# A change to a kernel

A Trainium2 kernel in Tile. Each change is traced through the code before it is run; then its result is given, and at the end why.

## The inputs

From the reference program:

~~~python
kernel_name = 'mk_hybrid_d2_jaxref_r8_0173d2'
~~~

The reference program's inputs, by name, type and shape:

~~~text
L0_attn_a_u: float32 [8, 512, 128]
L0_attn_a_a_params: float32 [64]
L0_attn_a_B_w: float32 [128, 128]
L0_attn_a_C_w: float32 [128, 128]
L0_attn_a_D: float32 [128]
L0_attn_b_Wq: float32 [4, 128, 128]
L0_attn_b_bq: float32 [4, 128]
L0_attn_b_Wk: float32 [4, 128, 128]
L0_attn_b_bk: float32 [4, 128]
L0_attn_b_Wv: float32 [4, 128, 128]
L0_attn_b_bv: float32 [4, 128]
L0_attn_b_Wo: float32 [4, 128, 128]
L0_attn_b_bo: float32 [4, 128]
L0_attn_b_W1: float32 [4, 128, 512]
L0_attn_b_b1: float32 [4, 512]
L0_attn_b_W2: float32 [4, 512, 128]
L0_attn_b_b2: float32 [4, 128]
L0_attn_b_ln1_s: float32 [4, 128]
L0_attn_b_ln1_b: float32 [4, 128]
L0_attn_b_ln2_s: float32 [4, 128]
L0_attn_b_ln2_b: float32 [4, 128]
L0_attn_b_lnf_s: float32 [128]
L0_attn_b_lnf_b: float32 [128]
L0_ffn_W1: float32 [512, 128]
L0_ffn_b1: float32 [512]
L0_ffn_W2: float32 [128, 512]
L0_ffn_b2: float32 [128]
L0_ffn_scale: float32 []
L1_attn_a_ln1_g: float32 [128]
L1_attn_a_ln1_b: float32 [128]
L1_attn_a_Wqkv: float32 [128, 384]
L1_attn_a_bqkv: float32 [384]
L1_attn_a_Wo: float32 [128, 128]
L1_attn_a_bo: float32 [128]
L1_attn_a_ln2_g: float32 [128]
L1_attn_a_ln2_b: float32 [128]
L1_attn_a_W1: float32 [128, 512]
L1_attn_a_b1: float32 [512]
L1_attn_a_W2: float32 [512, 128]
L1_attn_a_b2: float32 [128]
L1_attn_b_up_w: float32 [256, 128]
L1_attn_b_gate_w: float32 [256, 128]
L1_attn_b_conv_w: float32 [256, 4]
L1_attn_b_conv_b: float32 [256]
L1_attn_b_q_w: float32 [64, 256]
L1_attn_b_k_w: float32 [64, 256]
L1_attn_b_g_w: float32 [64, 256]
L1_attn_b_g_b: float32 [64]
L1_attn_b_tau_w: float32 [64, 256]
L1_attn_b_tau_b: float32 [64]
L1_attn_b_ig_w1: float32 [16, 256]
L1_attn_b_ig_w2: float32 [256, 16]
L1_attn_b_ig_b2: float32 [256]
L1_attn_b_residual_weight: float32 [256]
L1_attn_b_norm_weight: float32 [256]
L1_attn_b_down_w: float32 [128, 256]
L1_ffn_norm_scale: float32 [128]
L1_ffn_w_router: float32 [8, 128]
L1_ffn_w_up: float32 [8, 704, 128]
L1_ffn_w_down: float32 [8, 128, 352]
~~~

## The kernel

This version passes the check below. Parts that the changes do not touch are left out, as marked.

~~~python
import itertools
import math
from contextlib import ExitStack, contextmanager
import numpy as np
import concourse.bass as bass
import concourse.tile as tile
from concourse import mybir
from concourse._compat import with_exitstack
F32 = mybir.dt.float32
I32 = mybir.dt.int32
AF = mybir.ActivationFunctionType
ALU = mybir.AluOpType
AX = mybir.AxisListType
PSUM = bass.MemoryType.PSUM
SYNC = mybir.DependencyInfo(mybir.DependencyClass.Sync, mybir.DependencyReason.DATA)
P = 128
B = 8
S = 512
D = 128
NT = S // P
HALVES = 2
ATTENTION_BOUND = 60.0
TILES = (2 * B * S // HALVES + 8 * (P - 1)) // P
def braid(steps, width=2, lag=4):
    steps, live = iter(steps), []
    more = True
# ... lines 27 to 32 left out
        for one in list(live):
# ... lines 34 to 46 left out
        if i.engine in engines:
# ... lines 48 to 50 left out
def numpy_rearrange(a, pattern, sizes):
# ... lines 52 to 64 left out
    left, right = (parse(side) for side in pattern.split("->"))
    assert left[0] == right[0] == ["p"]
    left, right = left[1:], right[1:]
# ... lines 68 to 76 left out
class Place:
    def __init__(self, shape, real=None, banks=None, name=""):
        self.shape, self.real, self.banks, self.name = shape, real, banks, name
        self.uses = []
        self.ops, self.by_op = [], {}
        self.bank = None
class Ref:
    def __init__(self, place, steps=(), rows=None, idx=None):
        self.place, self.steps = place, steps
        self.rows = rows or (0, place.shape[0])
        self.idx = np.arange(math.prod(place.shape[1:])).reshape(place.shape[1:]) if idx is None else idx
# ... lines 88 to 90 left out
    def _then(self, step, rows=None, idx=None):
# ... lines 92 to 96 left out
        rows = (self.rows[0] + a, self.rows[0] + b)
        idx = self.idx[key[1:]] if len(key) > 1 else self.idx
        return self._then(lambda ap: ap[key], rows, idx)
    def rearrange(self, pattern, **sizes):
        return self._then(lambda ap: ap.rearrange(pattern, **sizes), None, numpy_rearrange(self.idx, pattern, sizes))
# ... lines 102 to 120 left out
class Face:
    def __init__(self, flow, engine):
        self.flow, self.engine = flow, engine
# ... lines 124 to 128 left out
class Flow:
# ... lines 130 to 136 left out
    def __init__(self, tc):
        self.tc, self.nc = tc, tc.nc
        self.ops, self.by_op = [], {}
        self.thread, self.age, self.worked = None, 0.0, {None: 0.0}
        for engine in ("tensor", "vector", "scalar", "gpsimd", "sync"):
            setattr(self, engine, Face(self, engine))
# ... lines 143 to 145 left out
    def have(self, tile):
        return Ref(Place(list(tile.shape), tile))
    def ps(self, shape, banks="a"):
        n = math.prod(shape[1:])
        ref = Ref(Place([P, 512], banks=banks))
        return shaped(ref[0 : shape[0], 0:n], shape[1:])
# ... lines 152 to 162 left out
    def several(self, engine, cost, calls):
        outs = [args[0] for _, args, _ in calls]
        ins = [v for _, args, kw in calls for v in (*args[1:], *kw.values()) if isinstance(v, Ref)]
        host = getattr(self.nc, engine)
        def emit():
            real = lambda v: v.real() if isinstance(v, Ref) else v
            for method, args, kw in calls:
                getattr(host, method)(*[real(v) for v in args], **{n: real(v) for n, v in kw.items()})
        return self.op([(engine, cost, emit, None)], ins, outs)
# ... lines 172 to 179 left out
        for refs, write in ((ins, False), (outs, True)):
# ... lines 181 to 215 left out
        for at in range(0, n, step):
# ... lines 217 to 222 left out
        return next((self.SETS[v] for v in (*args, *kw.values()) if isinstance(v, AF) and v in self.SETS), None)
# ... lines 224 to 263 left out
    def run(self, banks, reserve=1):
# ... lines 265 to 292 left out
        def room(o):
            at, taken = 0.0, []
            for g in o.groups:
                if g.bank is not None:
                    continue
                some = needs[g]
# ... lines 299 to 313 left out
        while len(order) < len(ops):
# ... lines 315 to 364 left out
            waiting = [x.rank for some in cands.values() for x in some]
# ... lines 366 to 370 left out
    def _outside(self, place):
# ... lines 372 to 375 left out
        seen, out, todo = set(), set(), list(inside)
# ... lines 377 to 393 left out
class Net:
    def __init__(self, ctx, tc, drams, offsets):
        self.tc, self.nc = tc, tc.nc
        self.drams, self.offsets = drams, offsets
        self.const = ctx.enter_context(tc.tile_pool(name="const", bufs=1))
        self.bufs = {}
        self.turn = 0
        self.turn_of = 0
        self.x = self.const.tile([P, B * NT, D], F32, name="x")
        self.packs = {}
    @contextmanager
    def banks(self, **bufs):
        before = self.bufs
        with self.tc.tile_pool(name="psum", bufs=2, space=PSUM, reuse_waits="tile") as self.psum:
# ... lines 408 to 410 left out
    def ps(self, shape, tag="a"):
        tag = tag if tag in self.bufs else "a"
        return self.psum.tile(shape, F32, tag=tag, name=f"ps_{tag}", bufs=self.bufs[tag])
# ... lines 414 to 420 left out
        for at in range(0, n, step):
            (queue or self.nc.sync).dma_start(t[:, at : at + step], dram[:, at : at + step])
        fields = {}
        for key, (at, shape) in self.offsets[name].items():
# ... lines 425 to 443 left out
    def norm(self, src, dst, n=NT, split=False):
        self.norm_end(src, dst, self.norm_start(src, n), split)
    def norm_start(self, src, n=NT):
# ... lines 447 to 449 left out
        rs = self.small.tile([P, n], F32, name="ln_rs")
# ... lines 451 to 455 left out
    def norm_end(self, src, dst, found, split=False):
        nc = self.nc
        mv, rs = found
# ... lines 459 to 471 left out
    def flip(self, src, dst, scale=None, bias=None, tag="b"):
        nc = self.nc
        pt = self.ps([P, NT, P], tag)
        for t in range(NT):
            nc.tensor.transpose(pt[:, t, :], src[:, t, :], self.ident)
        flat = pt.rearrange("p t d -> p (t d)")
# ... lines 478 to 493 left out
def mlp_up(k, pool, ht, w1, b1, func):
    nc = k.nc
    g = pool.tile([P, 4, S], F32, name="mlp_g")
    for c in range(4):
        ph = k.ps([P, S])
# ... lines 499 to 501 left out
def mlp_down(k, g, w2):
    nc = k.nc
    py = k.ps([P, NT, D], "c")
# ... lines 505 to 510 left out
def project(k, at, w, bias=None, tag="c"):
    nc = k.nc
    py = k.ps([P, NT, D], tag)
# ... lines 514 to 518 left out
class Lane:
    def __init__(self, base):
        self.base, self.words, self.at = base, base.shape[1], 0
    def take(self, *shape, at=None):
        n = math.prod(shape)
        at = self.at if at is None else at
        assert at + n <= self.words, (at, n, self.words)
        self.at = max(self.at, at + n)
        return shaped(self.base[:, at : at + n], shape)
class LnBits:
    def __init__(self, lane):
        self.st, self.mv = lane.take(NT, 6), lane.take(NT, 2)
        self.rs, self.nm = lane.take(NT), lane.take(NT)
# ... lines 532 to 538 left out
def f_normal(k, f, src, dst, bits, first=0, by=None):
    rs, nm = by or (bits.rs, bits.nm)
# ... lines 541 to 546 left out
def f_copy(f, out, in_):
    f.either(("scalar", "copy", (out, in_), {}), ("vector", "tensor_copy", (out, in_), {}))
def f_flip(k, f, src, dst):
    pt = f.ps([P, NT, P])
# ... lines 551 to 553 left out
class EncLane:
    WORDS = 3968
    def __init__(self, base):
        self.lane = lane = Lane(base)
        self.xe, self.hn, self.ht = lane.take(NT, D), lane.take(NT, D), lane.take(S)
        at = lane.at
        self.km, self.kp = lane.take(NT, D), lane.take(NT, D)
        self.qm, self.qp = lane.take(S), lane.take(S)
        self.g = lane.take(4, S, at=at)
        self.gs, self.kv = lane.take(D), lane.take(D + 16)
        self.att, self.at = lane.take(S, at=at), lane.take(NT, D, at=at + 512)
        self.den = lane.take(NT, 16)
        self.bits = LnBits(lane)
def encoder_fold(k, f, w, lane, late):
    L, H = 4, 16
# ... lines 569 to 599 left out
def encoder_steps(k, f, b, lane, w, wv, row):
    H, DK, L = 16, 8, 4
# ... lines 602 to 606 left out
    for l in range(L):
# ... lines 608 to 627 left out
        for u in range(2):
            pn = f.ps([P, 2, D + H])
# ... lines 630 to 650 left out
        for c in range(4):
            ph = f.ps([P, S])
# ... lines 653 to 657 left out
        py = f.ps([P, NT, D])
# ... lines 659 to 669 left out
class FrontLane:
    WORDS = 4136
    def __init__(self, base):
        lane = Lane(base)
        self.z, self.zt = lane.take(NT, D), lane.take(S)
        at = lane.at
        self.w1, self.w2 = lane.take(4, D), lane.take(4, D)
        self.g = lane.take(4, S)
        self.t1, self.t2, self.v, self.vc, self.vs, self.zd = (
            lane.take(S, at=at + 512 * j) for j in range(6)
        )
        self.bits = LnBits(lane)
def rotate_tables(k, f, w, lane, late):
# ... lines 683 to 685 left out
    sq = lane.take(2)
# ... lines 687 to 695 left out
    both = late.take(2, S)
# ... lines 697 to 720 left out
def rotate_steps(k, f, b, lane, tables):
# ... lines 722 to 725 left out
    f.gpsimd.tensor_tensor(n.zd.rearrange("p (t d) -> p t d", d=D), n.z, k.row["D"][:, None, :].to_broadcast([P, NT, D]), ALU.mult)
# ... lines 727 to 736 left out
    py = f.ps([P, NT, D])
    for t in range(NT):
        at = slice(t * P, (t + 1) * P)
# ... lines 740 to 742 left out
def lora_steps(k, f, b, lane, w, pair):
# ... lines 744 to 766 left out
    for c in range(4):
        ph = f.ps([P, S])
        f.tensor.matmul(ph, n.w1[:, c, :], n.zt, start=True, stop=True)
        f.scalar.activation(n.g[:, c, :], ph, AF.Gelu, bias=k.col["f_b1"][:, c : c + 1])
    py = f.ps([P, NT, D])
# ... lines 772 to 775 left out
class CausalLane:
    WORDS = 1024 + 4096 + 1024 + 2048 + 2 * 60 + 2 * B + 40
    def __init__(self, base):
        lane = Lane(base)
        self.rot = [lane.take(S), lane.take(S)]
        at = lane.at
        self.pr = [lane.take(4, S) for i in range(2)]
        self.qm, self.strips = lane.take(2, S), lane.take(NT, 16, 32)
        self.hn, self.ht = lane.take(NT, D, at=at), lane.take(S, at=at + 512)
        self.ra, self.rb = lane.take(S, at=at + 1024), lane.take(S, at=at + 1536)
        self.od = [lane.take(S, at=at + 2048 + 512 * i) for i in range(2)]
        self.rows = lane.take(12, D, at=at)
        self.bits = [(LnBits(lane), lane.take(NT), lane.take(NT)) for i in range(2)]
        self.top = lane.take(2, B)
        self.den = [lane.take(4 * NT, 2, 1) for i in range(2)]
# ... lines 791 to 796 left out
    fold0, cs, rows = att.rows[:, 0, :], att.rows[:, 1:3, :], att.rows[:, 3:12, :]
# ... lines 798 to 804 left out
    for to, at, n in jobs:
# ... lines 806 to 809 left out
        row = rows[0:1, at : at + n, :].rearrange("p a b -> p (a b)")
        f.vector.scalar_tensor_tensor(to[0:1, :], row, c, to[0:1, :], ALU.mult, ALU.add)
def causal_steps(k, f, b, w, att, lane, saved):
    x = f.have_x(b)
    bits, rs, nm = att.bits[b % 2]
# ... lines 815 to 832 left out
        add = (att.rot[i], att.ra, att.rb, ALU.add)
# ... lines 834 to 846 left out
        for i, u, at in cells:
# ... lines 848 to 863 left out
    def ended(p):
        od = att.od[p]
        f_copy(f, od, po[p])
        pt = f.ps([P, NT, P])
# ... lines 868 to 876 left out
    for p in range(2):
# ... lines 878 to 890 left out
        ):
# ... lines 892 to 910 left out
            pr = att.pr[turn % 2]
# ... lines 912 to 914 left out
            for _, _, at in cells:
                v = pr[:, :, at : at + P]
                f.gpsimd.affine_select(
# ... lines 918 to 922 left out
                    base=0,
                    channel_multiplier=-1,
                )
            waiting.append((cells, pr))
# ... lines 927 to 937 left out
    add = (x, x, z, ALU.add)
# ... lines 939 to 944 left out
    for c in range(4):
        ph = f.ps([P, S])
        f.tensor.matmul(ph, w["w1"][:, c * P : (c + 1) * P], lane.zt, start=True, stop=True)
        f.scalar.activation(lane.g[:, c, :], ph, AF.Gelu)
    py = f.ps([P, NT, D])
# ... lines 950 to 963 left out
def causal_general(k):
    nc, tc = k.nc, k.tc
    w = k.packs["l"]
    col, row = k.col, k.row
    H, DK = 16, 8
    with ExitStack() as stack:
        one = stack.enter_context(tc.tile_pool(name="cau1", bufs=1))
# ... lines 971 to 977 left out
            ht = k.work.tile([P, S], F32, name="zt")
# ... lines 979 to 997 left out
        for b in range(B):
# ... lines 999 to 1001 left out
            for t in range(NT):
# ... lines 1003 to 1005 left out
                for h in range(H):
# ... lines 1007 to 1018 left out
                    pr = pool.tile([P, 2, S], F32, name="pr", bufs=6)[:, 0, :]
# ... lines 1020 to 1022 left out
                    pt = k.ps([P, NT, P])
# ... lines 1024 to 1057 left out
            ht = k.work.tile([P, S], F32, name="zt")
# ... lines 1059 to 1064 left out
        braid((after(b) for b in range(B)), lag=3)
def moe_block(k, out=None):
    nc, tc = k.nc, k.tc
    w = k.packs["m"]
    E, HID, ROW = 8, 352, 1088
# ... lines 1070 to 1072 left out
    with ExitStack() as stack:
        pool = stack.enter_context(tc.tile_pool(name="moe", bufs=2))
        p3 = stack.enter_context(tc.tile_pool(name="moe3", bufs=3))
        def route(half):
            xs = k.slots_in[half]
            xn = pool.tile([P, n, D], F32, name="xn")
            ps = k.ps([P, n, E], "b")
            for q in range(seqs):
# ... lines 1081 to 1084 left out
                rs = k.small.tile([P, NT], F32, name="m_rs")
                sq = k.work.tile([P, NT, D], F32, name="hn")
# ... lines 1087 to 1091 left out
                xt = k.work.tile([P, S], F32, name="zt")
# ... lines 1093 to 1100 left out
            def wide(i):
# ... lines 1102 to 1116 left out
            flat = hot.rearrange("p t e -> p (t e)")
            pre, tot = k.ps([P, n, E], "c"), k.ps([P, n, E], "c")
            nc.tensor.matmul(pre, w["before"], flat, start=True, stop=True)
# ... lines 1120 to 1174 left out
            ex = pool.tile([1, TILES], F32, name="rex")
# ... lines 1176 to 1195 left out
        def experts(half, off, scattered):
            xs, ys = k.slots_in[half], k.slots_out[half]
            for first in range(0, TILES, 4):
# ... lines 1199 to 1201 left out
                got = nc.sync.dma_start(xr[:, 0:m, :], xs[rows].rearrange("(t p) d -> p t d", p=P))
                for one in scattered:
                    tc.add_manual_dep(got.ins, one.name, SYNC, reason="any of them may write here")
                pt = k.ps([P, 4, P], "b")
# ... lines 1206 to 1209 left out
                yr = p3.tile([P, 4, D], F32, name="yr")
                for j in range(m):
# ... lines 1212 to 1225 left out
                    pt = k.ps([P, 3, P], "b")
# ... lines 1227 to 1232 left out
                    py = k.ps([P, D], "c")
# ... lines 1234 to 1281 left out
def gated_general(k):
# ... lines 1283 to 1286 left out
    DI, K, C = 256, 64, 64
    NC = S // C
    with tc.tile_pool(name="gen1", bufs=1) as one, tc.tile_pool(name="gen", bufs=2) as pool:
# ... lines 1290 to 1292 left out
        low = [one.tile([17, S], F32, name=f"low{i}") for i in range(2)]
# ... lines 1294 to 1297 left out
        for pair in range(B // 2):
            zts, shs, sgs = [], [], []
            vt = pool.tile([P, NC, DI], F32, name="vt", bufs=1)
            for hb in range(2):
                b = 2 * pair + hb
                z = k.zin(b)
                zt = pool.tile([P, S], F32, name="gzt")
# ... lines 1305 to 1367 left out
            pt = keyed(3, "a")
# ... lines 1369 to 1392 left out
            pn = k.ps([P, S], "b")
# ... lines 1394 to 1405 left out
            for lev in range(7):
                if lev:
# ... lines 1408 to 1418 left out
                    left = right = xl
                else:
                    left, right = kn, qs
# ... lines 1422 to 1465 left out
            for hb in range(2):
                b = 2 * pair + hb
                rows = slice(64 * hb, 64 * hb + 64)
                xg = pool.tile([P, 2, S], F32, name="xg")
                x2 = pool.tile([P, 2, S], F32, name="x2")
                for vc in range(2):
                    vs = slice(vc * P, (vc + 1) * P)
                    po = k.ps([P, S])
                    for c in range(NC):
                        at = slice(c * C, (c + 1) * C)
# ... lines 1476 to 1478 left out
                    nc.vector.scalar_tensor_tensor(
                        xg[:, vc, :], shs[hb][:, vc, :], col["g_rw"][:, vc : vc + 1], po, ALU.mult, ALU.add
                    )
                    nc.vector.tensor_tensor(xg[:, vc, :], xg[:, vc, :], sgs[hb][:, vc, :], ALU.mult)
                    nc.scalar.activation(x2[:, vc, :], xg[:, vc, :], AF.Square)
                py, pz = k.ps([P, NT, D], "c"), k.ps([P, NT], "b")
                for t in range(NT):
                    at = slice(t * P, (t + 1) * P)
                    for vc in range(2):
                        nc.tensor.matmul(
                            py[:, t, :], xg[:, vc, at], down[:, vc, :], start=(vc == 0), stop=(vc == 1)
                        )
                    for vc in range(2):
                        nc.tensor.matmul(
                            pz[:, t : t + 1], x2[:, vc, at], ones, start=(vc == 0), stop=(vc == 1)
                        )
                rs = k.small.tile([P, NT], F32, name="g_rs")
                k.rsqrt(rs, pz, NT, 1e-5, 1.0 / DI)
                for t in range(NT):
                    xt = k.x[:, b * NT + t, :]
                    nc.vector.scalar_tensor_tensor(xt, py[:, t, :], rs[:, t : t + 1], xt, ALU.mult, ALU.add)
class MoeLane:
    N = HALVES * NT
    WORDS = 0
    def __init__(self, base, ints):
        n, e = B // HALVES * NT, 8
        lane = Lane(base)
        self.r, self.by = lane.take(8, n, e), lane.take(3, e, n)
        self.high = lane.take(2 * n, TILES, at=0)
# ... lines 1508 to 1514 stand in the diff
        self.saves, self.gathers, self.puts, self.loads, self.written = [], [], [], [], []
# ... lines 1516 to 1522 stand in the diff
        self.xn, self.y, self.low = xn, y, low
        self.zt = [lane.take(S) for i in range(2)]
# ... lines 1525 to 1536 stand in the diff
        ("vector", "tensor_scalar", (out, in_, by, None, ALU.mult), {}),
    )
def moe_ready(k, f, box):
    for g in box.g:
        f.gpsimd.memset(g, 0.0)
def moe_enter(k, f, w, b, h, box):
    E = 8
    q = b % (B // HALVES)
    x = f.have_x(b)
    bits, both, up = h.bits[q]
    nm = bits.rs
# ... lines 1548 to 1553 left out
    flat = both.rearrange("p a t -> p (a t)")
    f.gpsimd.tensor_tensor(flat, flat, k.mhalf[:, : 2 * NT], ALU.pow)
    one, rs = both[:, 0, :], both[:, 1, :]
    v.scalar_tensor_tensor(nm, bits.mv[:, :, 0], -1.0, rs, ALU.mult, ALU.mult)
    v.tensor_scalar(up, one, 1.0, None, ALU.add)
    v.scalar_tensor_tensor(bits.nm, bits.mv[:, :, 0], -1.0, one, ALU.mult, ALU.mult)
    xn = box.next("xn")
    f_normal(k, f, x, xn, bits, 0, (rs, nm))
    rows = k.rows_in[b // (B // HALVES)][q * S : (q + 1) * S].rearrange("(t p) d -> p t d", p=P)
    h.saves.append(f.op([("scalar", 0.45, lambda: k.nc.scalar.dma_start(rows, xn.real()), None)], [xn], [], after=h.gathers, lag=2.6))
    for t in range(NT):
        args = (x[:, t, :], x[:, t, :])
        f.either(
            ("scalar", "activation", (*args, AF.Identity), dict(scale=up[:, t : t + 1], bias=bits.nm[:, t : t + 1])),
            ("vector", "tensor_scalar", (*args, up[:, t : t + 1], bits.nm[:, t : t + 1], ALU.mult, ALU.add), {}),
        )
    pt, zt = f.ps([P, NT, P]), box.next("zt")
# ... lines 1571 to 1579 stand in the diff
    BIG_SCORE = 1.0e30
    n = B // HALVES * NT
    tc, nc = k.tc, k.nc
    s, e, key, hot1, s2, hot2, hot, at = (h.r[:, i] for i in range(8))
    m, q, c, off = h.m, h.q, h.c, h.off
    v = f.vector
    def wide(i):
        return m[:, i, :, None].to_broadcast([P, n, E])
    rev = w["rev"][:, None, :].to_broadcast([P, n, E])
    v.tensor_reduce(m[:, 0, :], s, AX.X, ALU.max)
    v.tensor_tensor(key, s, wide(0), ALU.is_equal)
    v.tensor_tensor(key, key, rev, ALU.mult)
    v.tensor_reduce(m[:, 3, :], key, AX.X, ALU.max)
    v.tensor_tensor(hot1, key, wide(3), ALU.is_equal)
    v.scalar_tensor_tensor(s2, hot1, -BIG_SCORE, s, ALU.mult, ALU.add)
    v.tensor_reduce(m[:, 4, :], s2, AX.X, ALU.max)
    v.tensor_tensor(key, s2, wide(4), ALU.is_equal)
    v.tensor_tensor(key, key, rev, ALU.mult)
    v.tensor_reduce(m[:, 5, :], key, AX.X, ALU.max)
    v.tensor_tensor(hot2, key, wide(5), ALU.is_equal)
    v.tensor_tensor(hot, hot1, hot2, ALU.add)
    flat = hot.rearrange("p t e -> p (t e)")
    both = f.ps([P, 2, n, E])
    pre, tot = both[:, 0], both[:, 1]
    f.tensor.matmul(pre, w["before"], flat, start=True, stop=True)
    f.tensor.matmul(tot, k.all1, flat, start=True, stop=True)
# ... lines 1606 to 1617 left out
    steps = w["iota"][:, None, 0:n].to_broadcast([P, E, n])
    v.tensor_scalar(q[:, 3, :], run[:, :, n - 1], 1.0 / P, None, ALU.mult)
    v.tensor_tensor(h.full, q[:, 3, :, None].to_broadcast([P, E, n]), steps, ALU.is_gt)
    v.tensor_reduce(q[:, 0, :], h.full, AX.X, ALU.add)
    v.tensor_tensor_scan(q[:, 1, :], k.all1[:, 0:E], q[:, 0, :], 0.0, ALU.mult, ALU.add)
    v.tensor_tensor(q[:, 2, :], q[:, 1, :], q[:, 0, :], ALU.subtract)
    v.tensor_tensor(run, run, num, ALU.subtract)
    v.scalar_tensor_tensor(
        at,
        q[:, 2, None, :].to_broadcast([P, n, E]),
# ... lines 1628 to 1633 left out
    for i, hot_i in enumerate((hot1, hot2)):
        v.tensor_tensor(key, hot_i, at, ALU.mult)
        v.tensor_reduce(m[:, 6 + i, :], key, AX.X, ALU.add)
    v.tensor_scalar(m[:, 6:8, :], m[:, 6:8, :], float(TILES * P - 1), None, ALU.min)
    v.tensor_tensor(
        h.own[0:1],
        w["iota"][0:1, 0:TILES, None].to_broadcast([1, TILES, E]),
        q[0:1, 1, None, :].to_broadcast([1, TILES, E]),
        ALU.is_ge,
    )
    v.tensor_reduce(h.ex[0:1], h.own[0:1], AX.X, ALU.add)
    v.tensor_scalar(h.ex[0:1], h.ex[0:1], float(E - 1), float(ROW), ALU.min, ALU.mult)
    v.tensor_copy(off, h.ex[0:1])
    v.tensor_tensor(e, s, wide(0), ALU.subtract)
# ... lines 1648 to 1650 left out
    v.tensor_tensor(e, e, wide(2), ALU.mult)
    for i, hot_i in enumerate((hot1, hot2)):
# ... lines 1653 to 1660 left out
    v.tensor_tensor(
        h.high,
        hi[:, :, None].to_broadcast([P, 2 * n, TILES]),
        w["iota"][:, None, 0:TILES].to_broadcast([P, 2 * n, TILES]),
# ... lines 1665 to 1671 stand in the diff
            low,
            lo[:, at : at + 4, None].to_broadcast([P, 4, P]),
            w["iota"][:, None, :].to_broadcast([P, 4, P]),
            ALU.is_equal,
# ... lines 1676 to 1687 stand in the diff
    v.scalar_tensor_tensor(spare, spare, float(2 * n * P), h.src, ALU.add, ALU.mult)
    v.tensor_tensor(spare, spare, pt, ALU.add)
    v.tensor_copy(h.put, spare)
    v.tensor_scalar(h.src, pt, 0.5, -0.75, ALU.mult, ALU.add)
    v.tensor_scalar(h.src, h.src, WHOLE, None, ALU.add)
    v.tensor_scalar(h.src, h.src, -WHOLE, 0.0, ALU.add, ALU.max)
    v.tensor_copy(h.get, h.src)
WHOLE = 1.5 * 2.0**23
def moe_experts(k, f, w, half, h, box):
    HID, ROW, E = 352, 1088, 8
    nc, tc = k.nc, k.tc
    xs, ys, off = k.rows_in[half], k.rows_out[half], h.off
    before, saved, h.gathers, h.puts, h.saves = h.loads, h.saves, [], [], []
# ... lines 1701 to 1710 left out
    def put(y, i):
        def emit():
# ... lines 1713 to 1718 left out
            if written:
                tc.declare_no_dep(made.ins, group=group, reason="no two of them write the same row")
# ... lines 1721 to 1724 left out
    def wide(i, held, pg, pv, xt, experts):
        def emit():
            o = held[i] = nc.values_load(
# ... lines 1728 to 1730 left out
                max_val=(E - 1) * ROW,
# ... lines 1732 to 1751 left out
    for first in range(0, TILES, 4):
        m = min(4, TILES - first)
        xr, xt, yr = box.next("xr"), box.next("xt"), box.next("yr")
# ... lines 1755 to 1759 left out
        pt, py = f.ps([P, 4, P]), f.ps([P, 4, D])
# ... lines 1761 to 1763 left out
        for j in range(m):
            i = first + j
            g, gt = box.next("g"), box.next("gt")
            pg, pv = f.ps([P, HID]), f.ps([P, HID])
            f.op([("tensor", 1.27, wide(i, held, pg, pv, xt[:, j, :], experts), None)], [xt[:, j, :], off, experts], [pg, pv])
# ... lines 1769 to 1771 left out
            pt = f.ps([P, 3, P])
            for q in range(3):
                f.tensor.transpose(pt[:, q, :], g[:, q * P : (q + 1) * P], k.ident)
            f_copy(f, gt, pt)
            f.op([("tensor", 0.68, deep(i, held, py[:, j, :], gt, experts), None)], [gt, experts], [py[:, j, :]])
        if first + m < TILES:
            scaled(f, yr[:, 0:m, :], py[:, 0:m, :], 0.5)
        for j in range(m):
            i = first + j
            if first + m == TILES:
                scaled(f, yr[:, j, :], py[:, j, :], 0.5)
            h.puts.append(
                f.op(
                    [("gpsimd", 1.26, put(yr[:, j, :], i), None)],
                    [yr[:, j, :], h.put[:, i : i + 1]],
# ... lines 1787 to 1791 left out
def moe_combine(k, f, half, h, ys_in, out=None):
    nc, tc = k.nc, k.tc
    c, written, h.loads = h.c, h.written, []
    ys = k.rows_out[half][1 : 1 + 2 * B // HALVES * S, :].rearrange("(t p i) d -> p t i d", p=P, i=2)
    def load(y, at):
        def emit():
            got = nc.sync.dma_start(y.real(), ys[:, at : at + 2])
            for one in written:
                tc.add_manual_dep(got.ins, one.name, SYNC, reason="any of them may write here")
        return emit
    for q in range(B // HALVES):
        b = half * (B // HALVES) + q
        x = f.have_x(b)
        for t in range(0, NT, 2):
            at, y = q * NT + t, next(ys_in)
# ... lines 1807 to 1809 left out
                    xt, ct = x[:, t + j, :], c[:, i, at + j : at + j + 1]
                    f.vector.scalar_tensor_tensor(xt, y[:, j, i, :], ct, xt, ALU.mult, ALU.add)
            if out is not None:
                def leave(b=b, x=x, t=t):
# ... lines 1814 to 1820 stand in the diff
        self.zt = [lane.take(S) for i in range(2)]
        self.sh = [lane.take(2, S) for i in range(2)]
        self.vt = [lane.take(NT, 256) for i in range(2)]
        at = lane.at
        self.ke, self.qe = lane.take(S), lane.take(S)
        top = lane.at
        self.u, self.pol, self.r, self.v, self.tau, self.lg, self.cum = (lane.take(S) for i in range(7))
        self.acc = [lane.take(NT, P, at=top + 6 * S), lane.take(NT, P)]
        self.sg = [lane.take(2, S, at=top + 1024 * i) for i in range(2)]
        self.st = lane.take(NT, 256, at=top + 4 * S)
        self.z = [lane.take(NT, D, at=top + 2 * S + S * i) for i in range(2)]
# ... lines 1832 to 1837 stand in the diff
        self.bits = [LnBits(lane) for i in range(2)]
        self.rs = [lane.take(NT) for i in range(2)]
def gated_fold(k, f, w, lane):
    DI = 256
    c = lane.take(D)
    f.vector.tensor_copy(c, k.ident)
    f.vector.memset(c[0:1, :], -1.0)
    f.vector.memset(c[:, 0:1], 0.0)
    thin, rest, bias = lane.take(D), lane.take(DI), lane.take(DI)
    at = k.offsets["g"]["ig2"][0]
    f.dma(bias[0:1], k.drams["g"][16:17, at : at + DI])
# ... lines 1849 to 1851 left out
    f.vector.tensor_copy(thin[0:16], pf[0:16])
    pw = f.ps([P, DI])
    f.tensor.matmul(pw, thin[0:16], w["ig2"][0:16, :], start=True, stop=True)
    f_copy(f, rest, pw)
    for to, of in ((w["ig2"], rest), (w["up"], w["up"]), (w["gate"], w["gate"])):
        pf = f.ps([P, DI])
        f.tensor.matmul(pf, c, of, start=True, stop=True)
        f_copy(f, to, pf)
    f.vector.tensor_copy(w["ig2"][0:1, :], bias[0:1])
    flat = w["qkgt"].rearrange("p a b -> p (a b)")
    f.vector.tensor_scalar(flat, flat, 0.5, None, ALU.mult)
    for i in range(2):
        down = w["down"][:, i, :]
        f.vector.tensor_scalar(down, down, k.col["g_nw"][:, i : i + 1], 0.5, ALU.mult, ALU.mult)
# ... lines 1866 to 1879 stand in the diff
    col, v = k.col, f.vector
    two, rows = [2 * pair, 2 * pair + 1], [slice(0, 64), slice(64, 128)]
    cw = col["g_cw"]
    bad = f.bad
# ... lines 1884 to 1887 left out
    for hb in range(2):
        x, z = f.have_x(two[hb]), n.z[hb]
# ... lines 1890 to 1892 left out
        f_flip(k, f, z, n.zt[hb])
    for hb in range(2):
        sh = n.sh[hb]
        for c in range(2):
            px = f.ps([P, S])
            f.tensor.matmul(px, w["up"][:, c * P : (c + 1) * P], n.zt[hb], start=True, stop=True)
# ... lines 1899 to 1906 left out
    def keyed(i):
        pk = f.ps([P, S])
        for c in range(2):
            f.several(
                "tensor",
                0.9,
                [
                    (
                        "matmul",
                        (pk[rows[hb]], w["qkgt"][:, c * 4 + i, :], n.sh[hb][:, c, :]),
                        dict(start=(c == 0), stop=(c == 1)),
# ... lines 1918 to 1922 left out
    pg, pt = keyed(2), keyed(3)
    gb = col["g_gb"]
    f.scalar.activation(n.v, pg, AF.Identity, bias=gb)
    f.scalar.activation(n.tau, pt, AF.Tanh, scale=0.5, bias=w["half_tb"])
# ... lines 1927 to 1933 left out
    g = n.pol
    product(g, g, n.r, ALU.add)
    v.tensor_scalar(n.lg, g, 2.0**-60, None, ALU.max)
    f.scalar.activation(n.lg, n.lg, AF.Ln)
# ... lines 1938 to 1950 stand in the diff
    v.tensor_tensor(n.lg, n.lg, n.v, ALU.min)
    v.scalar_tensor_tensor(g, n.tau, 1.0, g, ALU.add, ALU.mult)
    v.scalar_tensor_tensor(n.lg, n.tau, 1.0, n.lg, ALU.add, ALU.mult)
    v.tensor_tensor_scan(n.cum, w["within"], g, 0.0, ALU.mult, ALU.add)
# ... lines 1955 to 1965 left out
    for hb in range(2):
        vt = n.vt[hb]
        for at in range(0, NT, 2):
            pi, px = f.ps([P, 2, DI]), f.ps([P, 2, DI])
            for j in range(2):
                here = n.zt[hb][:, (at + j) * P : (at + j + 1) * P]
                f.tensor.matmul(pi[:, j, :], here, w["ig2"], start=True, stop=True)
            for j in range(2):
                here = n.zt[hb][:, (at + j) * P : (at + j + 1) * P]
# ... lines 1975 to 1978 left out
    for c in range(NT):
        at = slice(c * P, (c + 1) * P)
        f.several(
            "tensor",
            0.26,
            [("matmul", (pas[hb][:, c, :], n.ke[rows[hb], at], n.qe[rows[hb], at]), dict(start=True, stop=True)) for hb in range(2)],
        )
    pt = f.ps([P, NT - 1, P])
    for c in range(NT - 1):
        f.tensor.transpose(pt[:, c, :], n.ke[:, c * P : (c + 1) * P], k.ident)
    v.tensor_tensor(
        n.kt.rearrange("p c (h d) -> p c h d", h=2),
        pt.rearrange("p c (h d) -> p c h d", h=2),
# ... lines 1992 to 1994 left out
    for hb in range(2):
        for c in range(NT):
            v.scalar_tensor_tensor(n.acc[hb][:, c, :], pas[hb][:, c, :], n.rn[:, c, hb : hb + 1], w["seen"], ALU.mult, ALU.mult)
    for c in range(NT - 1):
        pu = f.ps([P, DI])
        f.several(
            "tensor",
            0.47,
            [("matmul", (pu[rows[hb]], n.kt[:, c, rows[hb]], n.vt[hb][:, c, :]), dict(start=True, stop=True)) for hb in range(2)],
# ... lines 2004 to 2009 left out
    for hb in range(2):
        sg = n.sg[hb]
        for c in range(2):
            pg = f.ps([P, S])
            f.tensor.matmul(pg, w["gate"][:, c * P : (c + 1) * P], n.zt[hb], start=True, stop=True)
            f.scalar.activation(sg[:, c, :], pg, AF.Tanh, scale=0.5)
            v.scalar_tensor_tensor(sg[:, c, :], sg[:, c, :], 1.0, pg, ALU.add, ALU.mult)
    for vc in range(2):
        vs = slice(vc * P, (vc + 1) * P)
        pos = [f.ps([P, S]), f.ps([P, S])]
        for c in range(NT):
            at = slice(c * P, (c + 1) * P)
            for hb in range(2):
                f.tensor.matmul(pos[hb][:, at], n.vt[hb][:, c, vs], n.acc[hb][:, c, :], start=True, stop=(c == 0))
            if c:
                f.several(
                    "tensor",
                    0.26,
                    [
                        ("matmul", (pos[hb][:, at], n.st[rows[hb], c, vs], n.qe[rows[hb], at]), dict(start=False, stop=True))
# ... lines 2030 to 2032 left out
        for hb in range(2):
            xg = n.sh[hb][:, vc, :]
            v.scalar_tensor_tensor(xg, xg, w["half_rw"][:, vc : vc + 1], pos[hb], ALU.mult, ALU.add)
            product(xg, xg, n.sg[hb][:, vc, :])
    for hb in range(2):
# ... lines 2038 to 2054 stand in the diff
            v.scalar_tensor_tensor(xt, py[:, t, :], rs[:, t : t + 1], xt, ALU.mult, ALU.add)
def both_blocks(k, saved, out):
    nc, tc = k.nc, k.tc
    WIDTH, FRONT = 4, 2
    E_ROW = 1024
    seqs = B // HALVES
    AGE, LATE = FIRST[:B], [a - FIRST[B] for a in FIRST[:B]]
    with tc.tile_pool(name="net", bufs=1) as one:
        f = Flow(tc)
# ... lines 2064 to 2070 stand in the diff
            def take(words):
                nonlocal at
                at += words
                return of[:, at - words : at]
            return take
        def fetch(b):
            f.dma(f.have_x(b), k.drams["u"][b].rearrange("(t p) d -> p t d", p=P), cost=P * S * 4 / f.BYTES)
        some, other = cut(left), cut(right)
        room_e = some(6800)
        lanes = [EncLane(some(EncLane.WORDS)) for i in range(WIDTH)]
        room_row = some(E_ROW)
        swing = other(CausalLane.WORDS)
        fronts = [FrontLane(other(FrontLane.WORDS)) for i in range(FRONT)]
        room_lc, room_f = other(2948), other(1024)
        shared = Lane(other(10 * D))
        late = Lane(other(1024 + 4 * D + 4 * (D + 16)))
# ... lines 2087 to 2100 left out
        for b in range(4, B):
# ... lines 2102 to 2104 left out
        nc.gpsimd.memset(shared.base.real(), 0.0)
        att = CausalLane(swing)
        k.less = one.tile([P, 1], F32, name="less")
# ... lines 2108 to 2111 left out
        tmp.at = 0
        tables = rotate_tables(k, f, wa, tmp, late)
        def before(b):
            f.turn(b, AGE[b])
            lane = next(turn)
            rotate_steps(k, f, b, lane, tables)
            lora_steps(k, f, b, lane, wf, pair)
        def behind(b):
            f.turn(b, AGE[b])
            lora_steps(k, f, b, next(turn), wf, pair)
        def causal(b):
            f.turn(b, LATE[b])
            causal_steps(k, f, b, wl, att, next(turn), saved)
        before(0)
        f.turn("fold", -400.0)
        tmp.at = 0
        wv = encoder_fold(k, f, we, tmp, late)
        for lane in lanes:
# ... lines 2130 to 2135 left out
        for b in range(WIDTH, B):
# ... lines 2137 to 2144 left out
        for b in range(WIDTH, B):
            behind(b)
            causal(b)
        causal_end(k, f, wl, att)
        some, other = cut(left), cut(right)
# ... lines 2150 to 2156 stand in the diff
        pairs = [GatedLane(other(GatedLane.WORDS)) for i in range(2)]
        kept = other(GATED_FOLD)
        low = [shaped(other(4 * P), (4, P)) for i in range(2)]
# ... lines 2160 to 2167 stand in the diff
            for b in range(half * seqs, half * seqs + seqs):
                f.turn(("enter", half, out is None), first)
                moe_enter(k, f, w, b, hs[half], box)
            f.turn(("route", half, out is None), first)
            moe_route(k, f, w, half, hs[half], box)
            f.turn(("experts", half, out is None), then)
            moe_experts(k, f, w, half, hs[half], box)
            f.turn(("combine", half, out is None), then)
            if out is not None and half:
                lane = Lane(pairs[0].base)
# ... lines 2178 to 2186 left out
        f.turn("fold", LATER)
# ... lines 2188 to 2193 left out
        worst, flag, said = f.have(k.worst), f.have(k.flag), f.have(k.said)
        f.vector.tensor_reduce(worst, f.bad, AX.X, ALU.max)
        pw = f.ps([P, P])
        f.tensor.transpose(pw[0:1], worst, k.ident)
        f.vector.tensor_reduce(flag, pw[0:1], AX.X, ALU.max)
        f.vector.tensor_copy(said, flag)
        moe(1, age[8], age[9], out)
        with k.banks(w=8):
            tiles = [k.ps([P, S], "w") for i in range(8)]
            f.run(BANKS)
            f.emit(tiles)
LATER = 700.0
AGES = [-33.0, -19.0, -149.0, -22.0, 62.0, 85.0, 147.0, -119.0, 102.0, -157.0]
FIRST = [30.0, 66.0, 62.0, 89.0, 185.0, 190.0, 210.0, 220.0, 327.0]
@with_exitstack
def net_kernel(ctx: ExitStack, tc: tile.TileContext, drams, offsets, out):
    nc = tc.nc
    k = Net(ctx, tc, drams, offsets)
    k.ident = k.load("ident", queue=nc.scalar)["ident"]
    k.col = k.load("col", queue=nc.scalar)
    k.mhalf = k.const.tile([P, 8], F32, name="mhalf")
# ... lines 2215 to 2219 left out
    k.all1 = k.const.tile([P, P], F32, name="all1")
    nc.gpsimd.memset(k.all1, 1.0)
    k.slots_in = [tc.dram_tile([TILES * P, D], F32, name=f"slots_in{i}") for i in range(HALVES)]
    k.slots_out = [tc.dram_tile([TILES * P, D], F32, name=f"slots_out{i}") for i in range(HALVES)]
# ... lines 2224 to 2228 left out
    k.rows_in = [tc.dram_tile([B // HALVES * S, D], F32, name=f"rows_in{i}") for i in range(HALVES)]
    k.rows_out = [tc.dram_tile([1 + 2 * B // HALVES * S + 2 * TILES * P, D], F32, name=f"rows_out{i}") for i in range(HALVES)]
    saved = tc.dram_tile([P, B * NT * D], F32, name="saved")
    k.row = k.load("row", queue=nc.gpsimd, rows=P)
    def place(name):
        return k.banks(**(dict(a=2, s=2, o=2) if name == "causal" else dict(a=4, b=2, c=2)))
    flat = k.x.rearrange("p t d -> p (t d)")
    both_blocks(k, saved, out)
    k.small = ctx.enter_context(tc.tile_pool(name="small", bufs=4))
    k.work = ctx.enter_context(tc.tile_pool(name="work", bufs=2))
    large = nc.values_load(k.said, min_val=0, max_val=1, skip_runtime_bounds_check_because="a comparison's result")
    with tc.If(large > 0):
        nc.sync.dma_start(flat, saved)
        with tc.tile_pool(name="w_m", bufs=1) as late:
            zero = late.tile([P, D], F32, name="zero")
            nc.gpsimd.memset(zero, 0.0)
            for t in k.slots_in:
                nc.gpsimd.dma_start(
                    t.rearrange("(t p) d -> p t d", p=P), zero[:, None, :].to_broadcast([P, TILES, D])
# ... lines 2248 to 2250 left out
            with tc.tile_pool(name="w_again", bufs=1) as pool:
# ... lines 2252 to 2257 left out
            with tc.tile_pool(name="w_again", bufs=1) as pool:
# ... lines 2259 to 2264 left out
class Pack:
    def __init__(self, rows, dtype=np.float32):
        self.rows, self.dtype = rows, dtype
        self.parts, self.offsets, self.at = [], {}, 0
    def add(self, name, a):
        a = np.asarray(a)
        assert a.dtype == self.dtype and a.shape[0] <= self.rows, (name, a.dtype, a.shape)
        flat = a.reshape(a.shape[0], -1)
        if a.shape[0] < self.rows:
            flat = np.concatenate([flat, np.zeros((self.rows - a.shape[0], flat.shape[1]), self.dtype)])
# ... lines 2275 to 2283 left out
    of = np.where(i <= 64, i, i - 64)
# ... lines 2285 to 2311 left out
    at = np.arange(B // HALVES * NT)[None, None, :] * P + i[:, None, None]
# ... lines 2313 to 2324 left out
def _layout(inp):
# ... lines 2326 to 2330 left out
    ident = Pack(P)
# ... lines 2332 to 2417 left out
    row = Pack(1)
# ... lines 2419 to 2433 left out
def kernel(**inputs):
# ... lines 2435 to 2439 left out
    for name, a in laid.items():
        arrays[f"in_{name}_dram"] = a
        drams[name] = nc.dram_tensor(f"in_{name}_dram", a.shape, mybir.dt.from_np(a.dtype), kind="ExternalInput").ap()
# ... lines 2443 to 2447 left out
~~~

## The check

Each version is built for the chip and then run in the instruction-level simulator with its race detector on. The run must end, and the outputs must be finite and agree with the reference within bounds. A version can fail by a data race, a semaphore race, a deadlock, NaN or inf, wrong values, a read of memory that it has not written, or a refusal by the build. The simulator fills memory that was never written with NaN and refuses most reads of bytes that still belong to an earlier tile. Tile gives a tile its slot at its first write; tiles of one tag take their slots in the order in which the code first writes them, while other ready work may be reordered; a deadlock over slots is found when the kernel is built. The race detector takes semaphore waits and drains, with what follows from them, as order. Queue order serves between TensorE's matmuls and transposes, except in the row-tile case below; on another engine it does not order a compute instruction's write after an earlier compute instruction's read, whatever the distance. It also counts as data races, when nothing orders them, two engines on one PSUM bank and 32-partition quadrant, reads included; two matmuls from different row tiles of one tiling mode into one bank and quadrant; and two Pool instructions in which different Q7 cores both read or both write the same 16 partitions, the cores being counted from each operand's start partition. A wait on an engine's compute instruction covers its earlier compute instructions. Most reads of SBUF or PSUM bytes last written under another tensor's name are refused, padding included.

## Change 1, to the kernel above

~~~diff
--- before.py
+++ after.py
@@ -1508,7 +1508,7 @@
         self.m, self.full, self.q = lane.take(8, n), lane.take(e, n), lane.take(4, e)
         self.c = lane.take(2, n)
         self.own = self.by.rearrange("p a e t -> p (a e t)")[:, 0 : TILES * e].rearrange("p (i e) -> p i e", e=e)
-        self.ex, self.src = lane.take(TILES), lane.take(TILES)
+        self.ex, self.src, self.got = lane.take(TILES), lane.take(TILES), lane.take(TILES)
         self.bits = [(LnBits(lane), lane.take(2, NT), lane.take(NT)) for i in range(B // HALVES)]
         self.get, self.put = ints[:, 0:TILES], ints[:, TILES : 2 * TILES]
         self.off = ints[0:1, 2 * TILES : 3 * TILES]
@@ -1516,7 +1516,7 @@
     @staticmethod
     def words():
         n, e = B // HALVES * NT, 8
-        return 8 * n * e + 8 * n + 4 * e * n + 4 * e + 2 * n + 2 * TILES + B // HALVES * NT * 13
+        return 8 * n * e + 8 * n + 4 * e * n + 4 * e + 2 * n + 3 * TILES + B // HALVES * NT * 13
 class ExpertLane:
     def __init__(self, base, xn, y, low):
         lane = Lane(base)
@@ -1525,12 +1525,29 @@
         self.xr, self.xt = [lane.take(4, D) for i in range(2)], [lane.take(4, P) for i in range(2)]
         self.g, self.gt = [lane.take(3 * P) for i in range(3)], [lane.take(3, P) for i in range(2)]
         self.yr = [lane.take(4, D) for i in range(2)]
+        self.thin = [self.yr[0][:, 0, :], self.yr[1][:, 0, :]]
         self.turn = {}
     WORDS = 1024 + 2048 + 1152 + 768 + 1024
     def next(self, name):
         i = self.turn[name] = self.turn.get(name, -1) + 1
         some = getattr(self, name)
         return some[i % len(some)]
+def narrow(k, f, lane, lefts, right, m):
+    pc = f.ps([P, P])
+    for i, (left, moving) in enumerate(zip(lefts, right)):
+        f.several(
+            "tensor",
+            0.26,
+            [
+                ("matmul", (pc[32 * g : 32 * g + 32], left, moving[:, g * P : (g + 1) * P]), dict(start=(i == 0), stop=(i + 1 == len(lefts))))
+                for g in range(4)
+            ],
+        )
+    flat = lane
+    f_copy(f, flat, pc)
+    pt = f.ps([P, P])
+    f.tensor.transpose(pt, flat, k.ident)
+    return pt.rearrange("p (g c) -> p g c", c=32)[:, :, 0:m]
 def scaled(f, out, in_, by):
     f.either(
         ("scalar", "activation", (out, in_, AF.Copy), dict(scale=by)),
@@ -1571,9 +1588,7 @@
     for t in range(NT):
         f.tensor.transpose(pt[:, t, :], xn[:, t, :], k.ident)
     scaled(f, zt, pt.rearrange("p t d -> p (t d)"), k.col["m_ns"])
-    pr = f.ps([P, NT, E])
-    for t in range(NT):
-        f.tensor.matmul(pr[:, t, :], zt[:, t * P : (t + 1) * P], w["wr"], start=True, stop=True)
+    pr = narrow(k, f, box.next("thin"), [w["wide"]], [zt], E)
     f.vector.tensor_copy(h.r[:, 0, q * NT : (q + 1) * NT, :], pr)
 def moe_route(k, f, w, half, h, box):
     E, ROW = 8, 1088
@@ -1665,7 +1680,7 @@
         ALU.is_equal,
     )
     v.tensor_tensor(h.high, h.high, dest[:, :, None].to_broadcast([P, 2 * n, TILES]), ALU.mult)
-    pt = f.ps([P, TILES])
+    ph = f.ps([P, P])
     for at in range(0, 2 * n, 4):
         low = box.next("low")
         v.tensor_tensor(
@@ -1676,12 +1691,25 @@
         )
         f.several(
             "tensor",
-            0.9,
+            0.5,
             [
-                ("matmul", (pt, low[:, j, :], h.high[:, at + j, :]), dict(start=(at + j == 0), stop=(at + j == 2 * n - 1)))
+                (
+                    "matmul",
+                    (ph[64 * (j % 2) : 64 * (j % 2) + TILES], h.high[:, at + j, :], low[:, j, :]),
+                    dict(start=(at + j < 2), stop=(at + j >= 2 * n - 2)),
+                )
                 for j in range(4)
             ],
         )
+    thin = box.next("thin")
+    pt = f.ps([P, 2, P])
+    for i in range(2):
+        some = slice(64 * i, 64 * i + TILES)
+        f_copy(f, thin[some], ph[some])
+        f.tensor.transpose(pt[:, i, 0:TILES], thin[some], k.ident[some, some])
+    v.tensor_copy(h.src, pt[:, 0, 0:TILES])
+    v.tensor_tensor(h.got, pt[:, 1, 0:TILES], h.src, ALU.add)
+    pt = h.got
     spare, steps = h.ex, w["iota"][:, 0:TILES]
     v.tensor_scalar(h.src, pt, 0.0, None, ALU.is_equal)
     v.tensor_scalar(spare, steps, float(2 * P), dest[:, 0:1], ALU.mult, ALU.add)
@@ -1814,7 +1842,7 @@
                     nc.sync.dma_start(out[b].rearrange("(t p) d -> p t d", p=P)[:, t : t + 2, :], x[:, t : t + 2, :].real())
                 f.op([("sync", 0.65, leave, None)], [x[:, t : t + 2, :]], [])
 class GatedLane:
-    WORDS = 10998
+    WORDS = 10998 + 0
     def __init__(self, base):
         lane = Lane(base)
         self.base = base
@@ -1832,6 +1860,7 @@
         self.half = [self.u, self.pol, self.r, self.v]
         here = lane.at
         self.kt, self.add = lane.take(NT - 1, P), lane.take(256)
+        self.thin = self.add[:, 0:P]
         self.sq = [lane.take(S, at=here), self.acc[1].rearrange("p a b -> p (a b)")]
         self.nn, self.rn = lane.take(NT, 2, 2), lane.take(NT, 2)
         self.most, self.edges = lane.take(2), lane.take(NT)
@@ -1866,14 +1895,17 @@
     some = lane.take(4)
     f.vector.tensor_scalar(some[:, 0:1], k.col["g_tb"], 0.5, None, ALU.mult)
     f.vector.tensor_scalar(some[:, 1:3], k.col["g_rw"], 0.5, None, ALU.mult)
-    f.vector.memset(some[:, 3:4], 1.0)
     seen = lane.take(P)
     f.gpsimd.memset(seen, 1.0)
     f.gpsimd.affine_select(
         out=seen, in_=seen, pattern=[[1, P]], compare_op=ALU.is_ge, fill=0.0, base=0, channel_multiplier=-1
     )
-    w["half_tb"], w["half_rw"], w["one"], w["seen"] = some[:, 0:1], some[:, 1:3], some[:, 3:4], seen
-GATED_FOLD = D + D + 2 * 256 + 4 + P
+    w["half_tb"], w["half_rw"], w["seen"] = some[:, 0:1], some[:, 1:3], seen
+    two = lane.take(32)
+    f.vector.memset(two, 0.0)
+    f.vector.tensor_copy(two[:, 0:2], w["two"])
+    w["two"] = two
+GATED_FOLD = D + D + 2 * 256 + 4 + P + 32
 def gated_steps(k, f, pair, n, w):
     DI, K = 256, 64
     BOUND, LARGE = 60.0, 1e12
@@ -1938,13 +1970,11 @@
     pk, pq = keyed(1), keyed(0)
     f_copy(f, n.ke, pk)
     scaled(f, n.qe, pq, K**-0.5)
-    pn = f.ps([P, NT, 2, 2])
     for i, t in enumerate((n.ke, n.qe)):
         square(n.sq[i], t)
     for i in range(2):
-        for t in range(NT):
-            f.tensor.matmul(pn[:, t, i, :], n.sq[i][:, t * P : (t + 1) * P], w["two"], start=True, stop=True)
-    v.tensor_scalar(n.nn, pn, 1e-24, 4.0, ALU.max, ALU.mult)
+        pn = narrow(k, f, n.thin, [w["two"]], [n.sq[i]], 2)
+        v.tensor_scalar(n.nn[:, :, i, :], pn, 1e-24, 4.0, ALU.max, ALU.mult)
     f.gpsimd.tensor_tensor(n.rn, n.nn[:, :, 0, :], k.mhalf[:, 0:1, None].to_broadcast([P, NT, 2]), ALU.pow)
     v.tensor_reduce(n.most[:, 0:1], n.nn, AX.XYZ, ALU.max)
     v.tensor_scalar(bad[:, 1 + 2 * pair : 2 + 2 * pair], n.most[:, 0:1], 4.0 * LARGE, None, ALU.is_gt)
@@ -2038,17 +2068,14 @@
         x, xg, x2 = f.have_x(two[hb]), n.sh[hb], n.vt[hb].rearrange("p a b -> p (a b)").rearrange("p (c s) -> p c s", c=2)
         for vc in range(2):
             square(x2[:, vc, :], xg[:, vc, :])
-        py, pz = f.ps([P, NT, D]), f.ps([P, NT])
+        py = f.ps([P, NT, D])
         for t in range(NT):
             at = slice(t * P, (t + 1) * P)
             for vc in range(2):
                 f.tensor.matmul(py[:, t, :], xg[:, vc, at], w["down"][:, vc, :], start=(vc == 0), stop=(vc == 1))
-        for t in range(NT):
-            at = slice(t * P, (t + 1) * P)
-            for vc in range(2):
-                f.tensor.matmul(pz[:, t : t + 1], x2[:, vc, at], w["one"], start=(vc == 0), stop=(vc == 1))
+        pz = narrow(k, f, n.thin, [k.all1[:, 0:32]] * 2, [x2[:, vc, :] for vc in range(2)], 1)
         rs = n.rs[hb]
-        v.tensor_scalar(rs, pz, 0.25 / DI, 1e-5, ALU.mult, ALU.add)
+        v.tensor_scalar(rs[:, :, None], pz, 0.25 / DI, 1e-5, ALU.mult, ALU.add)
         f.gpsimd.tensor_tensor(rs, rs, k.mhalf[:, :NT], ALU.pow)
         for t in range(NT):
             xt = x[:, t, :]
@@ -2064,7 +2091,7 @@
         f.bad = f.have(k.bad)
         whole = f.have(k.x)
         f.have_x = lambda b: whole[:, b * NT : (b + 1) * NT, :]
-        left = f.have(one.tile([P, 23696], F32, name="left"))
+        left = f.have(one.tile([P, 23800], F32, name="left"))
         right = f.have(one.tile([P, 24004], F32, name="right"))
         def cut(of):
             at = 0
@@ -2150,7 +2177,7 @@
         f.turn("load", -1000.0)
         room_m = some(8 * 1088)
         y = [shaped(some(4 * D), (2, 2, D)) for i in range(2)]
-        room_g, room_head = some(2338), some(304)
+        room_g, room_head, room_wide = some(2338), some(304), some(32)
         hs = [MoeLane(some(MoeLane.words()), some(3 * TILES + 3).bitcast(I32)) for i in range(HALVES)]
         rows = [shaped(some(NT * D), (NT, D)) for i in range(2)]
         room_x = some(ExpertLane.WORDS)
@@ -2160,8 +2187,11 @@
         w = f.load(k, "m", room_head, only=("wr", "rev", "before", "iota", "dest"))
         w |= f.load(k, "m", room_m, parts=8, only=("experts",))
         wg = f.load(k, "g", room_g)
+        w["wide"] = room_wide
         box = ExpertLane(room_x, rows, y, low)
         f.turn(("route", 0, True), LATER + AGES[0])
+        f.gpsimd.memset(room_wide, 0.0)
+        f.gpsimd.tensor_copy(room_wide[:, 0:8], w["wr"])
         moe_ready(k, f, box)
         age = [LATER + a for a in AGES]
         def moe(half, first, then, out=None):
~~~

### Trace

1. The hunks in order.
- `MoeLane`: `self.got` takes TILES words, and `words()` rises to `3 * TILES`.
- `ExpertLane.thin`: aliases of `yr[0][:, 0, :]` and `yr[1][:, 0, :]`.
- New `narrow`: one bank `pc`, a copy to SBUF, one bank `pt`.
- `moe_enter`: the router product goes through `narrow` with `w["wide"]`.
- `moe_route`: `ph` [P,P] replaces `pt` as accumulator with operands swapped, then two copies, two transposes into one `pt` [P,2,P], and a sum into `h.got`.
- `GatedLane`: `thin = add[:, 0:P]`; WORDS is unchanged.
- `gated_fold`: `one` is dropped and `two` is widened to 32 columns.
- `gated_steps`: `pn` and `pz` come from `narrow`.
- `both_blocks`: `left` grows to 23800, and `room_wide` is cut, zeroed and filled.

2. Sizes. TILES = (4096 + 1016) // 128 = 39. `MoeLane.words()` with n=16, e=8 is 1024+128+512+32+32+117+208 = 2053, where each of the four bits entries needs 24+8+4+4+8+4 = 52 words, 208 in all. With 120 integer words that is 2173 per half, 4346 for two. Left: 8704 + 1024 + 2338 + 304 + 32 + 4346 + 1024 + 6016 = 23788, within 23800. Right: 2*10998 + 932 + 1024 = 23952, within 24004. The fold takes 128+128+256+256+4+128+32 = 932, which equals `GATED_FOLD`. The two big tiles and `x` come to 191216 + 16384 = 207600 bytes of about 208 KiB usable; the constants are partly left out, so the full total cannot be formed. Growth is 416 bytes.

3. `narrow`, layout. For g=0 the output is `pc[0:32]` from `left` [128,32] and `moving[:, 0:128]`; g=1 gives `pc[32:64]` from columns 128:256; g=3 gives `pc[96:128]` from 384:512. All 128 partitions and 128 columns are written, so `f_copy(f, flat, pc)` reads nothing unwritten. After the transpose, `pt[p, 32g + c]` is the sum over k of `left[k,c] * moving[k, 128g+p]`, and the view `[:, :, 0:m]` gives [P,4,m]. That is the old `pr[:, t, :]` for m=8.

4. Do the four matmuls of `narrow` clear one another's bits or collide? `start=(i == 0)` is given per g. The Trainium skill's PSUM page says that a first matmul clears the bank only in the quadrants it writes; each g owns one quadrant. K is 128 for every g, so they are different column tiles on the full rows, which may share a bank. For `pz`, i=0 starts and i=1 adds in each quadrant. This closes.

5. Who writes the stationary operands? `room_wide` is zeroed, then `room_wide[:, 0:8]` takes `w["wr"]`, both ahead of any `moe_enter` in the code. `two` is zeroed, then columns 0:2 take the old `w["two"]`, and only then is the name replaced. `k.all1[:, 0:32]` comes from a memset of ones. GpSimd touches only SBUF here. Closed.

6. Does `n.thin` overwrite something live? `here` starts both `kt` (384 words) and `sq[0]` (512 words), and `add` starts at here+384. So `thin` is exactly `sq[0][:, 384:512]`. At i=0 the g=3 matmul reads those words before the traced copy into `thin`, and that copy needs `pc`, which all four matmuls produce. At i=1 the operand is `sq[1]`, which is `acc[1]` and disjoint. `sq[0]` has no later reader. In the `pz` use, `kt` and `add` have served their products, and x2 lies in `vt`. Closed by the data dependence through `pc`.

7. `box.next("thin")` alternates over `yr[0]` and `yr[1]`. The experts' `yr` is written by `scaled` and read by `put`, with `yr[:, j, :]` listed as an input of that op. The aliases sit on the same base, so they are seen as the same bytes. No second name is involved.

8. `moe_route`, accumulation. At at=0: j=0 writes `ph[0:39]` with start, j=1 writes `ph[64:103]` with start, j=2 and j=3 add to the same ranges. A middle trip, at=16, neither starts nor stops. At at=28: at+j = 30 and 31 stop. With M=39 a clear covers two quadrants: partitions 0-63 or 64-127, never the other group's. All rows are used, so these are column tiles only. The two partial sums hold even and odd slots, and their sum equals the old `pt` transposed. Values close.

9. The new transposes: `f.tensor.transpose(pt[:, i, 0:TILES], thin[some], k.ident[some, some])`. At i=0, `some` is 0:39, so input and identity start at partition 0 with K=39. At i=1, `some` is 64:103, so both start at partition 64 with K=39. The TensorE page of the Trainium skill takes the row position from the operands' start partition. With 39 rows each uses a 64-row tile, at rows 0 and 64. Each output covers all 128 partitions.

10. Which bank do they write? `pt = f.ps([P, 2, P])` is 256 fp32 words, 1 KiB, one bank. i=0 writes columns 0:39 and i=1 writes columns 128:167, in all four quadrants. Disjoint columns do not help: the Trainium skill's PSUM page says that two TensorE writes from different row tiles of one tiling mode into one bank and quadrant collide.

11. Does anything order the second transpose behind the first? It waits for the copy `thin[64:103] <- ph[64:103]`. That copy waits for the `ph` matmuls and touches neither `pt` nor `thin[0:39]`, so no wait passes through transpose 0. The readers `v.tensor_copy(h.src, pt[:, 0, 0:TILES])` and the add stand after both transposes in the code. TensorE queue order does not serve across row tiles. A scheduler that moved the reader of `pt[:, 0]` between them would order them; the body of `run` is left out, and no printed line asks for it.

12. By contrast, the row-tiled products with `n.ke[rows[hb], at]` use `pas[0]` and `pas[1]`, one accumulator per row half, so that code does not show a hidden wait inside one bank.

13. Remaining places: `rs[:, :, None]` is [P,4,1] and matches `pz`; `n.nn[:, :, i, :]` is [P,4,2] and matches `pn`. Both products read one PSUM tensor. `h.got` takes one PSUM input and one SBUF input. All legal.

14. Weighing: layout, values and aliases hold, and the space sums that can be formed fit. The fault that stands is the pair of transposes from row tiles 0 and 64 into one bank of `pt`, with no wait between them. It is expected in half 0's `moe_route`, reported as a PSUM data race. The remaining doubt is the unseen scheduler placing a reader between them, or adding order of its own.

Verdict before the run: it fails with a data race (chance of passing: 13 in 100).

### Result

The version failed with a data race.

~~~text
PsumBankConflict: PSUM bank conflict (core 0): PE WRITE(ps_w_105) and the earlier PE WRITE(ps_w_105) both use PSUM bank 3, partitions 0-31, and nothing orders them: the earlier instruction is PE instruction #3499 and engine PE is only synchronized with PE instructions through #3498. PSUM collision: two Tensor Engine matmuls from different row tiles (stationary operands at SBUF partitions 0 and 64, tiling mode 64x128) write the same PSUM bank quadrant (partitions 0-127 and 0-127) without ordering. The PE array runs different row tiles of one tiling mode concurrently; on trn2 this is NRT error 1004 (PSUM_COLLISION) at 4 or more fp32 columns per matmul and silently wrong sums at 1-2 columns.
Prior Instruction I-7549 :  PE Matmult wait:S[Activation_49]>=1123 out=[dt.float32@ps_w_105_set:[[512, 128], [1, 39]]] in=[dt.float32@w_ident_59_set:[[128, 39], [1, 39]], dt.float32@left_92_set+22764:[[23800, 39], [1, 128]]] start_tensor_calc=True stop_tensor_calc=True is_transpose=True tile_size=(64, 128) tile_position=(0, 0)  update:S[PE_49]++1
Current Instruction I-7551 :  PE Matmult wait:S[Activation_49]>=1124 out=[dt.float32@ps_w_105_set+128:[[512, 128], [1, 39]]] in=[dt.float32@w_ident_59_set+8256:[[128, 39], [1, 39]], dt.float32@left_92_set+1545964:[[23800, 39], [1, 128]]] start_tensor_calc=True stop_tensor_calc=True is_transpose=True tile_size=(64, 128) tile_position=(64, 0)  update:S[PE_49]++1
~~~

## Trying a fix

Steps 9 to 11 found this: I-7549 and I-7551 are the two transposes in `moe_route`, from stationary rows 0 and 64, into bank 3; the wait Activation_49>=1124 covers only the second copy. Each transpose needs its own bank; that keeps both free of an added wait.

~~~diff
--- before.py
+++ after.py
@@ -1703,11 +1703,11 @@
         )
     thin = box.next("thin")
-    pt = f.ps([P, 2, P])
+    pts = [f.ps([P, TILES]) for i in range(2)]
     for i in range(2):
         some = slice(64 * i, 64 * i + TILES)
         f_copy(f, thin[some], ph[some])
-        f.tensor.transpose(pt[:, i, 0:TILES], thin[some], k.ident[some, some])
-    v.tensor_copy(h.src, pt[:, 0, 0:TILES])
-    v.tensor_tensor(h.got, pt[:, 1, 0:TILES], h.src, ALU.add)
+        f.tensor.transpose(pts[i], thin[some], k.ident[some, some])
+    v.tensor_copy(h.src, pts[0])
+    v.tensor_tensor(h.got, pts[1], h.src, ALU.add)
     pt = h.got
     spare, steps = h.ex, w["iota"][:, 0:TILES]
~~~

Each `f.ps` makes its own `Place`, so the row tiles at 0 and 64 write different banks while both are live, and the Vector reads guard reuse. The section now uses `ph` and two outputs, three places against two before; SBUF is unchanged. The remaining risk is the unseen scheduler's room for one more bank, or a later fault in the gated half or the experts that the stop hid. Values stay the same, so a pass is likely. Chance of passing: 83 in 100.

The patched version passed the check.

The run confirms that separate outputs remove the conflict and that no second fault hid behind it in the check; the patched version was not run on a chip. It cures the fault without an added wait, at the price of at most one more PSUM bank at a time. That the two outputs get different banks rests on left-out lines of `run`; the pass bears it out. One reading was off: "covers only the second copy". A wait on an engine's compute instruction covers its earlier compute instructions too; what it leaves uncovered is the first transpose. The printed code shows no other place to mend.

## Why change 1 failed

The deciding rule is the one that step 10 gives: different row tiles of one mode must not write one bank and quadrant at the same time. By the rules of the check, queue order does not keep them apart. Before the change, `low[:, j, :]` was the stationary operand on all 128 rows, so there was no second row tile.

A chip would be harmed wherever the two transposes overlap in time: the message names error 1004 at four or more fp32 columns per matmul, and each transpose here writes 39. This kernel on a chip: not run.

The trace in hindsight. The trace's forecast was right, with the right cause; steps 9 to 11 decided it and hold. Step 6 rested partly on left-out lines for "`sq[0]` has no later reader" and for the uses of `kt` and `add`; step 12 rested on `pas`, whose definition is left out. The failing run settles step 11's open doubt about the unseen scheduler: it put no ordering reader between the pair. The constants' space, left open in step 2, fitted, since the build reached the simulator. The patched version's pass bears out the layout, values and aliases of the other steps as far as the check tests them.

To carry over. When a change packs several transposes or matmuls into one PSUM tile, compare the start partitions of their SBUF operands: operands that take different row positions (0, 32, 64 or 96) in one tiling mode are different row tiles. Where their outputs share a 32-partition quadrant, they need separate banks, a wait or an explicit drain, even with disjoint columns.
